# A change to a kernel

A Trainium2 kernel in raw Bass. Each change is traced through the code before it is run; then its result is given, and at the end why.

## The inputs

From the reference program:

~~~python
kernel_name = 'mk_adj_resnorm_d4_adj_r2_1a0648'
~~~

The reference program's inputs, by name, type and shape:

~~~text
x: float32 [3327, 64]
adj: float32 [3327, 3327]
L0_gnn_weights: float32 [4, 64, 64]
L0_gnn_bias: float32 [64]
L1_gnn_t: float32 [1]
L1_gnn_B: float32 [64, 64]
L1_gnn_W1: float32 [65, 128]
L1_gnn_b1: float32 [128]
L1_gnn_W2: float32 [128, 64]
L1_gnn_b2: float32 [64]
L2_gnn_weight: float32 [64, 64]
L2_gnn_bias: float32 [64]
L3_gnn_weight: float32 [64, 64]
L3_gnn_bias: float32 [64]
~~~

## The kernel

This version passes the check below. Parts that the changes do not touch are left out, as marked.

~~~python
import struct
from contextlib import ExitStack
import concourse.bass as bass
from concourse import mybir
F32 = mybir.dt.float32
BF16 = mybir.dt.bfloat16
U16 = mybir.dt.uint16
I32 = mybir.dt.int32
ALU = mybir.AluOpType
ACT = mybir.ActivationFunctionType
AX_X = mybir.AxisListType.X
P = 128
N = 3327
D = 64
NB = (N + P - 1) // P
NP = NB * P
HB = NB // 2
EPS = 1e-5
CHUNKS = [(0, 4), (4, 3), (7, 3), (10, 3)]
NC = len(CHUNKS)
PAIRS = NB // 2
assert sum(c for _, c in CHUNKS) == HB and NB % 2 == 0
CUT = 100
UNIT = 128
DIAG = 128
MASK_BIAS = float(UNIT * CUT - UNIT * DIAG)
UNSCALE = 2.0 ** 27
NEAR = 0.5
ROOT = 1.39459825
MID = -0.04442543
FAR = 1.32681359 ** 2
C3 = -0.40685946
TANH_CLIP = 1.0 - 1e-5
MIN_NORM = 1e-15
SMALL = 0.0625
SERIES = [1 / 11, 1 / 9, 1 / 7, 1 / 5, 1 / 3, 1.0]
COLS = {}
# ... lines 38 to 42 left out
NCONST = _at
SLOT = NB * P
STEP6 = 4
SLOTS6 = 8
FULL6 = NB // STEP6
REST6 = NB - FULL6 * STEP6
ON_POOL = [jb % 2 == 0 for jb in range(NB)]
NF = D + 3
KA, KB = 2 * D, D + 16
RING = 4
QUARTER = P // 4
S_RING = HB
AHEAD6 = 6
LN_STEPS = 11
ROOT_AT = (1, 21)
FIN_ALL = 13
RS_RING = 6
def rs_buf(s):
    return s % RS_RING
def rs_gap(s):
    return RS_RING if s >= RS_RING else next(d for d in range(1, HB + 1) if (s - d) % HB % RS_RING == s)
def bf16_parts(v):
    parts = []
    for _ in range(3):
# ... lines 67 to 71 left out
ROOT_PARTS = bf16_parts(struct.unpack("<f", struct.pack("<f", ROOT))[0])
def gnn_kernel(nc, a_blocks, xt, wcat, consts, tri, out):
    with ExitStack() as ctx:
        def sb(name, shape, dt=F32):
            return ctx.enter_context(nc.sbuf_tensor(name, shape, dt))
        def sem(name):
            return ctx.enter_context(nc.semaphore(name))
        slots = sb("slots", [P, HB * SLOT])
        REGION = NB * D
        work = sb("work", [P, 5 * REGION])
        cst = sb("cst", [P, NCONST])
        tri_sb = sb("tri_sb", [P, 3, P], BF16)
        stats = sb("stats", [P, NB, 6])
        small = sb("small", [P, 8, NB])
# ... lines 86 to 88 left out
        banks = ctx.enter_context(nc.psum_tensor("banks", [P, 8, 512], F32))
        hbias = cols[:, 9:10]
        def const(name, rows=P):
            a, b = COLS[name]
            return cst[0:rows, a:b]
# ... lines 94 to 96 left out
        xt_sb = slots[0:D + 1, (HB - 1) * SLOT:HB * SLOT]
        def words(a, n):
            return work[:, a:a + n]
        def region(n):
            return words((n + 1) * REGION, REGION)
        def halves(n):
            return region(n).rearrange("p (h w) -> p h w", h=2)
        def rows(n, h, s0, cnt):
            return halves(n)[:, h, s0 * D:(s0 + cnt) * D]
        def blocks(n):
            return region(n).rearrange("p (b c) -> p b c", c=D)
        doubled = words(0, REGION).rearrange("p (j c) -> p j c", c=D)
        wcat_sb = work[0:D + 1, 0:4 * D]
        u_all = words(REGION, 4 * REGION).rearrange("p (u b c) -> p u b c", u=4, c=D)
        XW3, XW2, XW1, XW0 = 0, 1, 2, 3
        X1, X2 = 1, 3
        yt_w = (512, 384)
        yt = [words(REGION + 512 * n, yt_w[n]) for n in range(2)]
        assert all(cnt * P <= yt_w[c % 2] for c, (_, cnt) in enumerate(CHUNKS))
        rsp = words(REGION + sum(yt_w), RS_RING * P).rearrange("p (b i) -> p b i", i=P)
        zx = words(0, 512).rearrange("p (b c) -> p b c", c=P)
        zxt = words(512, 512)
        ht = words(1024, 512)
        SPL_W = 3 * D // 2
        seven, ten = CHUNKS[2][0], CHUNKS[3][0]
        spl_at = {0: 3 * REGION, HB: 2 * REGION - seven * SPL_W, HB + seven: 3 * REGION + HB * SPL_W, HB + ten: 0}
        assert REGION + 512 + yt_w[1] + seven * SPL_W <= 2 * REGION and (HB + ten - seven) * SPL_W <= REGION
        assert sum(yt_w) + RS_RING * P <= REGION
        def split_of(j, cnt=1):
            first = max(b for b in spl_at if b <= j)
            return words(spl_at[first] + (j - first) * SPL_W, cnt * SPL_W).bitcast(BF16).rearrange("p (j c) -> p j c", c=3 * D)
        at = (HB - ten) * SPL_W
# ... lines 129 to 134 left out
        nf = words(0, NB * (D + 1)).rearrange("p (b c) -> p b c", c=D + 1)
        at = NB * (D + 1)
        v3 = words(at, REGION).rearrange("p (b c) -> p b c", c=D)
# ... lines 138 to 140 left out
        agg_flat = words(at + 512, 4 * D)
        tmp6 = words(at + 768, 4 * D).rearrange("p (b c) -> p b c", c=D)
        aggt = words(at + 1024, 2 * P)
        parts = words(at + 1280, 128).bitcast(BF16)[:, 0:NB * 9].rearrange("p (b c) -> p b c", c=9)
        ex = words(at + 1408, 512)
        assert at + 1920 <= (X2 + 1) * REGION
        x3 = blocks(X2)
        t8 = SLOTS6 * SLOT
        ua, ub, va, vb = (slots[0:k, t8 + n * SLOT // 2:t8 + (n + 1) * SLOT // 2].bitcast(BF16)
                          for n, k in enumerate((KA, KB, KA, KB)))
        nat_w = (KA + KB) // 2 * NB
        nu, nv = (slots[:, t8 + 2 * SLOT + n * nat_w:t8 + 2 * SLOT + (n + 1) * nat_w].bitcast(BF16)
                  .rearrange("p (b c) -> p b c", c=KA + KB) for n in range(2))
        assert 2 * nat_w <= 2 * SLOT
        st = [slots[:, t8 + 2 * SLOT + 512 * n:t8 + 2 * SLOT + 512 * (n + 1)] for n in range(S_RING)]
        sq = [slots[:, t8 + 4 * SLOT + 512 * n:t8 + 4 * SLOT + 512 * (n + 1)] for n in range(2)]
        assert 512 * S_RING <= 2 * SLOT
# ... lines 158 to 177 left out
        ln_c = sem("norm_chain")
        ve = sem("variance_ready")
# ... lines 180 to 191 left out
        nat = sem("features_ready")
        ft_t = sem("features_turned")
        ft_c = sem("features_copied")
        g_done = sem("forms_done")
        q_done = sem("squares_done")
        t_rdy = sem("weights_before_a")
        sd_rdy = sem("s_ready_vector")
# ... lines 199 to 204 left out
        e6, b6, z6, t6, c6, o6, y6 = (sem(f"ball_{n}") for n in (
            "sum_in_sbuf", "sum_turned", "agg_ready", "agg_turned", "turned_in_sbuf", "out", "out_read"))
        a_used = sem("pass5_chunk_used")
        th = sem("act_result_ready")
        vr = sem("act_input_ready")
        fin = sem("final_chain")
        stored = sem("stored")
        block = ctx.enter_context(nc.Block())
        @block.sync
        def _(sp):
            sp.dma_start(xt_sb, xt).then_inc(x_ld, 16)
            sp.dma_start(wcat_sb, wcat).then_inc(x_ld, 16)
            sp.dma_start(cst[:, :], consts).then_inc(c_ld, 16)
            sp.dma_start(tri_sb[:, :, :], tri).then_inc(c_ld, 16)
            for s in range(HB):
                if s == HB - 1:
                    sp.wait_ge(u_ps, NB)
                sp.dma_start(a_flat[:, s], a_blocks[HB + s]).then_inc(ld[s], 16)
            for c, (s0, cnt) in enumerate(CHUNKS):
                for s in range(s0, s0 + cnt):
                    sp.wait_ge(prod, c + 1)
                    sp.wait_ge(rs_sum, s + 1)
                    sp.dma_start(a_flat[:, s], a_blocks[s]).then_inc(ld[s], 16)
            with sp.Fori(2, 5) as g:
                for c, (s0, cnt) in enumerate(CHUNKS):
                    for s in range(s0, s0 + cnt):
                        sp.wait_ge(prod, g * (2 * NC) + (c + 1 - 2 * NC))
                        sp.wait_ge(rs_sum, HB + s + 1)
                        sp.dma_start(a_flat[:, s], a_blocks[((g + 1) % 2) * HB + s]).then_inc(ld[s], 16)
            for c, (s0, cnt) in enumerate(CHUNKS):
                for s in range(s0, s0 + cnt):
                    sp.wait_ge(ci, 2 * NB * (c + 1))
                    sp.dma_start(a_flat[:, s], a_blocks[s]).then_inc(ld[s], 16)
            wide = slots[:, 0:SLOTS6 * SLOT].rearrange("p (t w) -> p t w", t=2)
            with sp.Fori(2, FULL6) as t:
                sp.wait_ge(a_used, t - 1)
                src = a_blocks[0:FULL6 * STEP6].rearrange("(t b) p w -> t p b w", b=STEP6)
                sp.dma_start(wide[:, t % 2].rearrange("p (b w) -> p b w", b=STEP6), src[t]).then_inc(ld6, 16)
                sp.wait_ge(ld6, 16 * t - 16)
                sp.sem_inc(arrived, 1)
            sp.wait_ge(a_used, FULL6 - 1)
            sp.dma_start(a_flat[:, 0:REST6, :] if FULL6 % 2 == 0 else a_flat[:, STEP6:STEP6 + REST6, :],
                         a_blocks[FULL6 * STEP6:NB].rearrange("b p w -> p b w")).then_inc(ld6, 16)
            sp.wait_ge(ld6, 16 * (FULL6 - 1))
            sp.sem_inc(arrived, 1)
            sp.wait_ge(fin, FIN_ALL)
            full = N // P
            sp.dma_start(out[0:full * P].rearrange("(b p) c -> p b c", p=P), v3[:, 0:full, :]).then_inc(stored, 16)
            sp.dma_start(out[full * P:N], v3[0:N - full * P, full, :]).then_inc(stored, 16)
            sp.wait_ge(stored, 32)
        def a6(par, jb, cnt):
            return a_slot[:, par * STEP6:par * STEP6 + cnt, jb, :]
        def split(ap, cnt):
            return ap[:, 0:cnt * P].rearrange("p (b i) -> p b i", i=P)
        def over_chunks(eng, body):
            body(0, 0, STEP6, True, STEP6)
            with eng.Fori(0, FULL6 // 2 - 1) as pair:
                body(pair * 2 + 1, 1, STEP6, False, STEP6)
                body(pair * 2 + 2, 0, STEP6, False, STEP6)
            body(FULL6 - 1, 1, STEP6, False, REST6)
            body(FULL6, 0, REST6, False, 0)
        def form_bank(par, jb):
            return 4 + (par * NB + jb) % RING
        @block.gpsimd
        def _(pool):
            with pool.Fori(0, 6) as g:
                for s in range(HB):
                    pool.wait_ge(ld[s], 16 * g + 16)
                    pool.sem_inc(arrived, 1)
            pool.wait_ge(fl_i, 1)
            fast = pool.value_load(flag_i[0:1, 0:1], min_val=0, max_val=1)
            def weighted(t, par, cnt, first, nxt):
                for jb in range(NB):
                    if not ON_POOL[jb]:
                        continue
                    pool.wait_ge(arrived, t + (6 * HB - 1))
                    pool.wait_ge(t_rdy, t * NB + (RING + jb + 1))
                    s = split(st[jb % S_RING], cnt)
                    nc.gpsimd.tensor_tensor(s, s, a6(par, jb, cnt), ALU.mult).then_inc(sp_rdy, 1)
            with pool.If(fast != 0):
                over_chunks(pool, weighted)
            with pool.Else():
                pool.wait_ge(fl_i, 1)
        @block.tensor
        def _(pe):
# ... lines 290 to 326 left out
            def chunks_ready(signal, base):
                return {0: (signal, base + NC)} | {HB + s0: (signal, base + (NC + 1 + c)) for c, (s0, _) in enumerate(CHUNKS)}
            def last_chunk(c):
                return (c - 1) % NC
# ... lines 331 to 436 left out
            def aggregate(par, cnt, jb, s):
                side = jb % 2
                pe.matmul(banks[side * D:(side + 1) * D, par, 0:cnt * P], nf[:, jb, 0:D], s[:, 0:cnt * P],
                          start=(jb < 2), stop=(jb >= NB - 2))
            def last_column(cnt, jb, s):
                q = jb % 4
                pe.matmul(banks[q * QUARTER:(q + 1) * QUARTER, 3, 0:cnt * P], nf[:, jb, D + 1 - QUARTER:D + 1],
                          s[:, 0:cnt * P], start=(jb < 4), stop=(jb >= NB - 4)).then_inc(s_used, 1)
# ... lines 445 to 452 left out
            def turn6(t, cnt):
                pe.wait_ge(z6, t + 1)
                for i in range(cnt // 2):
                    last = pe.transpose(banks[:, 2, i * P:(i + 1) * P], agg_flat[:, i * P:(i + 1) * P], ident)
                last.then_inc(t6, 1)
# ... lines 458 to 463 left out
            def chunk_of(v, t, w):
                if isinstance(t, int):
                    return v[:, t * STEP6 * P:t * STEP6 * P + w]
                return v[:, 0:FULL6 * STEP6 * P].rearrange("p (t w) -> p t w", t=FULL6)[:, t, :]
            def forms(t, par, cnt, jb):
                pe.wait_ge(t_rdy, t * NB + (jb + 1))
                o = banks[:, form_bank(par, jb), 0:cnt * P]
                pe.matmul(o, ua[:, jb * P:(jb + 1) * P], chunk_of(va, t, cnt * P), start=True, stop=False)
                pe.matmul(o, ub[:, jb * P:(jb + 1) * P], chunk_of(vb, t, cnt * P), start=False, stop=True)\
                    .then_inc(g_done, 1)
            def near(t, par, cnt, first, nxt):
                for jb in range(NB):
                    if jb + AHEAD6 < NB:
                        forms(t, par, cnt, jb + AHEAD6)
                    elif nxt:
                        forms(t + 1, 1 - par, nxt, jb + AHEAD6 - NB)
                    if not first:
                        if jb == 5:
                            back6(t - 1, STEP6)
                        if jb == 12:
                            turn6(t - 1, STEP6)
                        if jb == 16:
                            out6(t - 1, STEP6)
                    if jb == 0:
                        pe.wait_ge(e6, t + 1)
                    done = sum(ON_POOL[:jb + 1])
                    if ON_POOL[jb]:
                        pe.wait_ge(sp_rdy, t * sum(ON_POOL) + done)
                    else:
                        pe.wait_ge(sd_rdy, t * (NB - sum(ON_POOL)) + (jb + 1 - done))
                    aggregate(par, cnt, jb, st[jb % S_RING])
                    if jb % 4 == 3 or jb == NB - 1:
                        if jb == 3:
                            pe.wait_ge(e6, t + 2)
                        for b in range(jb // 4 * 4, jb + 1):
                            last_column(cnt, b, st[b % S_RING])
            with pe.If(fast != 0):
                pe.wait_ge(nat, 1)
                turned = 0
                for src, off, k in ((nu, 0, KA), (nu, KA, KB), (nv, 0, KA), (nv, KA, KB)):
                    for b0 in range(0, NB, 8):
                        pe.wait_ge(ft_c, turned + 1)
                        for b in range(b0, min(b0 + 8, NB)):
                            last = pe.transpose(banks[0:k, 4 + turned % RING, :].bitcast(BF16)[:, (b - b0) * P:(b - b0 + 1) * P],
                                                src[:, b, off:off + k], tri_sb[:, 2, :])
                        last.then_inc(ft_t, 1)
                        turned += 1
                pe.wait_ge(ft_c, RING + turned)
                for jb in range(AHEAD6):
                    forms(0, 0, STEP6, jb)
                over_chunks(pe, near)
            with pe.Else():
                turned = 0
                for rnd in range(3):
                    pe.wait_ge(nat, rnd + 1)
                    for b0 in range(0, NB, 4):
                        pe.wait_ge(ft_c, turned + 1)
                        for b in range(b0, min(b0 + 4, NB)):
                            last = pe.transpose(banks[0:NF, 4 + turned % RING, (b - b0) * P:(b - b0 + 1) * P],
                                                gu[:, b, :], ident)
                        last.then_inc(ft_t, 1)
                        turned += 1
                pe.wait_ge(ft_c, RING + turned)
                def general(t, par, cnt, first, nxt):
                    for jb in range(NB):
                        pe.wait_ge(t_rdy, t * NB + (jb + RING))
                        for b, v in ((4, vt), (5, vt2)):
                            ins = pe.matmul(banks[:, b, 0:cnt * P], ut[:, jb * P:(jb + 1) * P], chunk_of(v, t, cnt * P),
                                            start=True, stop=True)
                        ins.then_inc(g_done, 1)
                        if not first:
                            if jb == 5:
# ... lines 536 to 550 left out
        def _(act):
# ... lines 552 to 560 left out
            def root(nb):
                act.activation(small[:, 3, 0:nb], small[:, 2, 0:nb], ACT.Sqrt).then_inc(rt, 1)
# ... lines 563 to 576 left out
            def tanh4(m, c):
                w = CHUNKS[c][1] * P
                act.wait_ge(h4, m + 1)
                act.activation(ht[:, 0:w], banks[:, 5, 0:w], ACT.Tanh, bias=hbias).then_inc(a4, 1)
# ... lines 581 to 601 left out
            with act.Fori(0, 2) as k:
                for c in range(NC):
                    for i in range(NB):
# ... lines 605 to 611 left out
                        if c == ROOT_AT[0] and i == ROOT_AT[1]:
                            with act.If(k != 0):
                                act.wait_ge(ve, 4 * NC + 1)
                                root(HB)
            sums5(2 * NC - 1, NC - 1)
            act.wait_ge(ve, 4 * NC + 2)
            root(HB)
            act.wait_ge(fl_i, 1)
            fast = act.value_load(flag_i[0:1, 0:1], min_val=0, max_val=1)
            def sums6(t, par, cnt):
                act.wait_ge(s_used, t * NB + (S_RING + NB))
                act.wait_ge(b6, t + 1)
                act.copy(ot[:, 0:cnt * P], banks[:, par, 0:cnt * P])
                act.copy(ex[:, 0:cnt * P], banks[:, 3, 0:cnt * P]).then_inc(e6, 1)
            def turned6(t, cnt):
                act.wait_ge(t6, t + 1)
                act.copy(aggt[:, 0:cnt // 2 * P], banks[:, 2, 0:cnt // 2 * P]).then_inc(c6, 1)
            def squares(t, par, cnt, first, nxt):
                for jb in range(NB):
                    w = cnt * P
                    act.wait_ge(g_done, t * NB + (jb + 1))
                    act.wait_ge(t_rdy, t * NB + (jb + RING - 1))
                    act.activation(sq[jb % 2][:, 0:w], banks[:, form_bank(par, jb), 0:w], ACT.Square,
                                   bias=cols[:, 10:11]).then_inc(q_done, 1)
                    if not first and jb == AHEAD6:
                        sums6(t - 1, 1 - par, STEP6)
                    if not first and jb == 19:
                        turned6(t - 1, STEP6)
            with act.If(fast != 0):
                turned = 0
                for dst, k in ((ua, KA), (ub, KB), (va, KA), (vb, KB)):
                    for b0 in range(0, NB, 8):
                        if turned % 2 == 0:
                            w = min(8, NB - b0) * P
                            act.wait_ge(ft_t, turned + 1)
                            act.wait_ge(ft_c, turned + RING)
                            act.copy(dst[:, b0 * P:b0 * P + w], banks[0:k, 4 + turned % RING, :].bitcast(BF16)[:, 0:w])\
                                .then_inc(ft_c, 1)
                        turned += 1
                over_chunks(act, squares)
            with act.Else():
                turned = 0
                for dst in (ut, vt, vt2):
                    for b0 in range(0, NB, 4):
                        w = min(4, NB - b0) * P
                        act.wait_ge(ft_t, turned + 1)
                        act.copy(dst[:, b0 * P:b0 * P + w], banks[0:NF, 4 + turned % RING, 0:w]).then_inc(ft_c, 1)
                        turned += 1
                def general(t, par, cnt, first, nxt):
                    with act.Fori(0, NB) as jb:
                        w = cnt * P
                        it = t * NB + jb
                        act.wait_ge(gv, 2 * it + 1)
                        act.activation(gen[3][:, 0:w], gen[2][:, 0:w], ACT.Sqrt).then_inc(ga, 1)
                        act.wait_ge(gv, 2 * it + 2)
                        act.activation(gen[5][:, 0:w], gen[4][:, 0:w], ACT.Ln, bias=1.0, scale=1.0)
# ... lines 668 to 675 left out
                            with act.Else():
                                act.wait_ge(fl_i, 1)
                over_chunks(act, general)
            sums6(FULL6, FULL6 % 2, REST6)
            turned6(FULL6, REST6)
            act.wait_ge(vr, 1)
            act.activation(small[:, 1, :], small[:, 0, :], ACT.Sqrt).then_inc(th, 1)
            act.wait_ge(vr, 2)
            act.activation(small[:, 5, :], small[:, 4, :], ACT.Tanh).then_inc(th, 1)
            act.wait_ge(ve, 4 * NC + 3)
            root(NB)
        @block.vector
        def _(dve):
            linked = [0]
            def chain(ins):
                linked[0] += 1
                ins.then_inc(link, 1)
                dve.wait_ge(link, linked[0])
            for s, n in ((u_sb, 1), (y_rdy, 2), (bk, 2), (freed, 2), (c4, 1), (a4, 1), (y4, 2), (c_done, 3), (w_rdy, RING),
# ... lines 695 to 710 left out
            def natural(c):
                return banks[:, 2 + c % 2, 0:CHUNKS[c][1] * D]
            def pass0(n, k, c):
                dve.wait_ge(bk, n + 3)
                o = rows(XW2, (k + 1) % 2, *CHUNKS[c])
                dve.scalar_tensor_tensor(o, natural(c), 2.0, o, ALU.mult, ALU.add).then_inc(freed, 1)
# ... lines 717 to 735 left out
            def norm(*args):
                for _ in norm_parts(*args):
                    pass
            def norm_parts(y, x, base, nb, roots):
                n = [0]
                def step(ins):
                    n[0] += 1
                    ins.then_inc(ln_c, 1)
                    dve.wait_ge(ln_c, base + n[0])
                def col(i):
                    return stats[:, 0:nb, i]
                mean, dif, var, std, rec = (small[:, i, 0:nb] for i in (0, 1, 2, 3, 4))
                dve.tensor_tensor(mean, col(1), col(4), ALU.add)
                dve.tensor_tensor(dif, col(1), col(4), ALU.subtract)
                step(dve.tensor_tensor(var, col(2), col(5), ALU.add))
                step(dve.tensor_scalar(mean, mean, 0.5, None, ALU.mult))
                step(dve.tensor_tensor(dif, dif, dif, ALU.mult))
                step(dve.scalar_tensor_tensor(var, dif, D / 4.0, var, ALU.mult, ALU.add))
                step(dve.tensor_scalar(var, var, 0.25 / D, EPS / 4, ALU.mult, ALU.add))
                dve.sem_inc(ve, 1)
                yield
                step(dve.tensor_tensor(x, y, mean.unsqueeze(2).to_broadcast([P, nb, D]), ALU.subtract))
                yield
                dve.wait_ge(rt, roots + 1)
                step(dve.reciprocal(rec, std))
                step(dve.tensor_tensor(rec, rec, var, ALU.mult))
                step(dve.tensor_tensor(std, std, rec, ALU.add))
                step(dve.reciprocal(rec, std))
                yield
                step(dve.tensor_tensor(x, x, rec.unsqueeze(2).to_broadcast([P, nb, D]), ALU.mult))
                assert n[0] == LN_STEPS
            def stats_of(ap, s0, cnt):
                for s in range(s0, s0 + cnt):
                    last = dve.bn_stats(stats[:, s, :], ap[:, (s - s0) * D:(s - s0 + 1) * D])
                return last
            def by_block(ap):
                return ap.rearrange("p (s c) -> p s c", c=D)
# ... lines 773 to 835 left out
            def squares_of(h, first, n, buf):
                b = h * HB + first
                chain(dve.tensor_tensor(by_block(buf), x3[:, b:b + n, :], x3[:, b:b + n, :], ALU.mult))
                chain(dve.tensor_reduce(nrm[:, b:b + n], by_block(buf), AX_X, ALU.add))
# ... lines 840 to 901 left out
            def factors():
                chain(dve.tensor_tensor(g1, g1, beta, ALU.mult))
                chain(dve.tensor_scalar(g1, g1, cols[:, 4:5], None, ALU.mult))
                chain(dve.tensor_tensor(bg1, bb, g1, ALU.mult))
            def some(t, cnt, ap, width):
                if isinstance(t, int):
                    return ap[:, t * STEP6 * width:(t * STEP6 + cnt) * width]
                return ap[:, 0:FULL6 * STEP6 * width].rearrange("p (t w) -> p t w", t=FULL6)[:, t, :]
            GATHER = 7
            def gather6(t, cnt):
                n = [0]
                def step(ins):
                    n[0] += 1
                    ins.then_inc(gl, 1)
                    dve.wait_ge(gl, t * GATHER + n[0])
                x = by_block(some(t, cnt, region(X2), D))
                o = banks[:, 2, 0:cnt * (D + 1)].rearrange("p (b c) -> p b c", c=D + 1)
                tmp, e = tmp6[:, 0:cnt, :], cols[:, 4:4 + cnt]
                dve.wait_ge(b6, t + 2)
                step(dve.tensor_tensor(tmp, o[:, :, 0:D], x, ALU.mult))
                step(dve.tensor_reduce(e, tmp, AX_X, ALU.add))
                step(dve.scalar_tensor_tensor(e, e, -2.0, o[:, :, D], ALU.mult, ALU.add))
                step(dve.tensor_tensor(e, e, some(t, cnt, g1, 1), ALU.mult))
                step(dve.tensor_tensor(tmp, x, e.unsqueeze(2).to_broadcast([P, cnt, D]), ALU.mult))
                step(dve.tensor_tensor(agg[:, 0:cnt, :], o[:, :, 0:D],
                                       some(t, cnt, bg1, 1).unsqueeze(2).to_broadcast([P, cnt, D]), ALU.mult))
                step(dve.tensor_tensor(agg[:, 0:cnt, :], agg[:, 0:cnt, :], tmp, ALU.subtract))
                dve.sem_inc(z6, 1)
                assert n[0] == GATHER
            def read6(t, cnt):
                dve.wait_ge(o6, t + 1)
                dve.tensor_tensor(by_block(some(t, cnt, words(NB * (D + 1), REGION), D)), by_block(banks[:, 2, 0:cnt * D]),
                                  const("lb3").unsqueeze(1).to_broadcast([P, cnt, D]), ALU.add).then_inc(y6, 1)
            def near(t, par, cnt, first, nxt):
                def times_a(jb):
                    s = split(st[jb % S_RING], cnt)
                    dve.wait_ge(arrived, t + (6 * HB - 1))
                    dve.wait_ge(t_rdy, t * NB + (RING + jb + 1))
                    dve.tensor_tensor(s, s, a6(par, jb, cnt), ALU.mult).then_inc(sd_rdy, 1)
                for jb in range(NB):
                    w = cnt * P
                    dve.wait_ge(q_done, t * NB + (jb + 1))
                    dve.wait_ge(s_used, t * NB + (jb + 1))
                    dve.scalar_tensor_tensor(st[jb % S_RING][:, 0:w], sq[jb % 2][:, 0:w], FAR,
                                             banks[:, form_bank(par, jb), 0:w], ALU.add, ALU.mult).then_inc(t_rdy, 1)
                    if jb and not ON_POOL[jb - 1]:
                        times_a(jb - 1)
                    if jb == NB - 1 and not ON_POOL[jb]:
                        times_a(jb)
                    if not first:
                        if jb == 3:
                            dve.wait_ge(sd_rdy, t * (NB - sum(ON_POOL)))
                            dve.wait_ge(sp_rdy, t * sum(ON_POOL))
                            dve.sem_inc(a_used, 1)
                        if jb == 12:
                            gather6(t - 1, STEP6)
                        if jb == 23:
                            read6(t - 1, STEP6)
            with dve.If(fast != 0):
                saved = linked[0]
                xb = nf[:, :, 0:D]
                chain(dve.tensor_copy(nu[:, :, 0:D], xb))
                dve.tensor_copy(nu[:, :, D:2 * D], nu[:, :, 0:D])
                chain(dve.tensor_tensor(nu[:, :, KA:KA + D], xb, nu[:, :, 0:D], ALU.subtract))
                dve.tensor_scalar(nv[:, :, 0:D], nu[:, :, 0:D], -2.0, None, ALU.mult)
                dve.tensor_scalar(nv[:, :, D:2 * D], nu[:, :, KA:KA + D], -2.0, None, ALU.mult)
                dve.tensor_scalar(nv[:, :, KA:KA + D], nu[:, :, 0:D], -2.0, None, ALU.mult)
                r = tmp6.rearrange("p b c -> p (b c)")[:, 0:NB]
                for at_, src in ((0, nb_), (3, beta)):
                    chain(dve.tensor_copy(parts[:, :, at_], src))
                    chain(dve.tensor_tensor(r, src, parts[:, :, at_], ALU.subtract))
                    chain(dve.tensor_copy(parts[:, :, at_ + 1], r))
                    chain(dve.tensor_tensor(parts[:, :, at_ + 2], r, parts[:, :, at_ + 1], ALU.subtract))
                chain(dve.tensor_copy(parts[:, :, 6:9], parts[:, :, 0:3]))
                ex = KA + D
                for i, (a, b) in enumerate(((0, 0), (0, 1), (1, 0), (1, 1), (0, 2), (2, 0))):
                    dve.tensor_copy(nu[:, :, ex + i:ex + i + 7:6], parts[:, :, a:a + 4:3])
                    dve.tensor_copy(nv[:, :, ex + i:ex + i + 7:6], parts[:, :, 3 + b:3 + b + 4:3])
                dve.memset(nu[:, :, ex + 12:ex + 15], 1.0)
                dve.memset(nu[:, :, ex + 15:ex + 16], 0.0)
                for i, part in enumerate(ROOT_PARTS):
                    dve.memset(nv[:, :, ex + 12 + i:ex + 13 + i], -part)
                dve.memset(nv[:, :, ex + 15:ex + 16], 0.0).then_inc(nat, 1)
                factors()
                turned = 0
                for dst, k in ((ua, KA), (ub, KB), (va, KA), (vb, KB)):
                    for b0 in range(0, NB, 8):
                        if turned % 2 == 1:
                            w = min(8, NB - b0) * P
                            dve.wait_ge(ft_t, turned + 1)
                            dve.wait_ge(ft_c, turned + RING)
                            dve.tensor_copy(dst[:, b0 * P:b0 * P + w], banks[0:k, 4 + turned % RING, :].bitcast(BF16)[:, 0:w])\
                                .then_inc(ft_c, 1)
                        turned += 1
                over_chunks(dve, near)
                linked[0], saved = saved, linked[0]
            with dve.Else():
                NT = (NB + 3) // 4
                chain(dve.memset(gu[:, :, D + 1:D + 3], 1.0))
                chain(dve.tensor_copy(gu[:, :, 0:D], x3))
                dve.tensor_copy(gu[:, :, D], nrm).then_inc(nat, 1)
                dve.wait_ge(ft_c, RING + NT)
                chain(dve.memset(gu[:, :, D + 2:D + 3], 0.0))
                chain(dve.memset(gu[:, :, D:D + 1], 1.0))
                dve.tensor_scalar(gu[:, :, 0:D], x3, -2.0, None, ALU.mult)
                dve.tensor_copy(gu[:, :, D + 1], nrm).then_inc(nat, 1)
                dve.wait_ge(ft_c, RING + 2 * NT)
                chain(dve.memset(gu[:, :, D + 1:D + 2], 1.0))
                dve.tensor_copy(gu[:, :, D], nrm).then_inc(nat, 1)
                factors()
                KG = 26
# ... lines 1013 to 1017 left out
                        def step(ins):
                            n[0] += 1
                            ins.then_inc(gc, 1)
                            dve.wait_ge(gc, it * KG + n[0])
# ... lines 1022 to 1061 left out
                            with dve.Else():
                                dve.wait_ge(fl_i, 1)
                over_chunks(dve, general)
            gather6(FULL6, REST6)
            read6(FULL6, REST6)
            nf_ = [0]
            def fstep(ins):
                nf_[0] += 1
                ins.then_inc(fin, 1)
                dve.wait_ge(fin, nf_[0])
            dve.wait_ge(y6, FULL6 + 1)
            sqo = nf[:, :, 0:D]
            ss, root, rec, vn, tanh = (small[:, i, :] for i in (0, 1, 2, 4, 5))
            fstep(dve.tensor_tensor(sqo, v3, v3, ALU.mult))
            fstep(dve.tensor_reduce(ss, sqo, AX_X, ALU.add))
            dve.sem_inc(vr, 1)
            dve.wait_ge(th, 1)
            fstep(dve.tensor_scalar(root, root, MIN_NORM, None, ALU.max))
            fstep(dve.reciprocal(rec, root))
            fstep(dve.tensor_tensor(rec, rec, ss, ALU.mult))
            fstep(dve.tensor_tensor(vn, rec, root, ALU.add))
            fstep(dve.tensor_scalar(vn, vn, 0.5, MIN_NORM, ALU.mult, ALU.max))
            dve.sem_inc(vr, 1)
            fstep(dve.reciprocal(rec, vn))
            dve.wait_ge(th, 2)
            fstep(dve.tensor_tensor(rec, rec, tanh, ALU.mult))
            fstep(dve.tensor_tensor(v3, v3, rec.unsqueeze(2).to_broadcast([P, NB, D]), ALU.mult))
            fstep(dve.tensor_tensor(v3, v3, x3, ALU.add))
            fstep(stats_of(words(NB * (D + 1), REGION), 0, NB))
            norm(v3, v3, (4 * NC + 2) * LN_STEPS, NB, 4 * NC + 2)
            dve.sem_inc(fin, 1)
            assert nf_[0] + 1 == FIN_ALL
def kernel(**inputs):
    import numpy as np
    import ml_dtypes
    import concourse.bacc as _bacc
    from concourse import mybir as _mybir
    from concourse.bass_utils import run_bass_kernel_spmd as _run
    g = {k: np.ascontiguousarray(v) for k, v in inputs.items()}
    f32 = np.float32
    adj = np.zeros((NP, NP), f32)
    adj[:N, :N] = g["adj"]
    a_blocks = np.ascontiguousarray(adj.reshape(NB, P, NB, P).transpose(0, 3, 2, 1)).reshape(NB, P, NB * P)
    xt = np.zeros((D + 1, NP), f32)
    xt[:D, :N] = g["x"].T
    xt[D] = 1.0
    w = g["L0_gnn_weights"]
    wcat = np.zeros((D + 1, 4 * D), f32)
    for i, k in enumerate((3, 2, 1, 0)):
        wcat[:D, i * D:(i + 1) * D] = w[k]
    wcat[D, 3 * D:] = g["L0_gnn_bias"]
    consts = np.zeros((P, NCONST), f32)
    def put(name, a, row=0, col=0):
        first = COLS[name][0] + col
        consts[row:row + a.shape[0], first:first + a.shape[1]] = a
    put("ident", np.eye(P, dtype=f32))
    for half in (0, D):
        put("lw3", g["L3_gnn_weight"], half, half)
    put("sel", (np.arange(P) % QUARTER == QUARTER - 1).astype(f32)[:, None])
    for half in (0, D):
        put("fold", np.eye(D, dtype=f32), half)
        put("bt", g["L1_gnn_B"].T, half)
        put("lw2", g["L2_gnn_weight"], half)
    put("qb", g["L1_gnn_B"].T)
    put("qb", np.eye(D, dtype=f32), D)
    put("w1", g["L1_gnn_W1"][:D], D)
    put("w2", g["L1_gnn_W2"])
    for name, key in (("b2", "L1_gnn_b2"), ("lb2", "L2_gnn_bias"), ("lb3", "L3_gnn_bias")):
        put(name, np.repeat(g[key][None], P, 0))
    put("tcol", np.repeat(g["L1_gnn_t"][None], P, 0))
    put("w1t", g["L1_gnn_W1"][D][:, None])
    put("b1", g["L1_gnn_b1"][:, None])
    put("valid", (np.arange(P) < N - (NB - 1) * P).astype(f32)[:, None])
    put("one", np.ones((P, 1), f32))
    k, j = np.indices((P, P))
    t0 = np.where(k > j, -UNIT, 0) + np.where(k == j, UNIT * DIAG, 0)
    t1 = -UNIT - t0
    tri = np.stack([t0, t1, np.eye(P)], 1).astype(ml_dtypes.bfloat16)
    nc = _bacc.Bacc("TRN2", target_bir_lowering=False, num_devices=1)
    arrays = {"a_blocks": a_blocks, "xt": xt, "wcat": wcat, "consts": consts, "tri": tri}
    args = [nc.dram_tensor(n, a.shape, _mybir.dt.from_np(a.dtype), kind="ExternalInput").ap() for n, a in arrays.items()]
    args.append(nc.dram_tensor("out", (N, D), _mybir.dt.float32, kind="ExternalOutput").ap())
    gnn_kernel(nc, *args)
    r = _run(nc, [arrays], core_ids=[0])
    return r.results[0]["out"]
~~~

## The check

Each version is built for the chip and then run in the instruction-level simulator with its race detector on. The run must end, and the outputs must be finite and agree with the reference within bounds. A version can fail by a data race, a semaphore race, a deadlock, NaN or inf, wrong values, a read of memory that it has not written, or a refusal by the build. The simulator fills memory that was never written with NaN and refuses most reads of bytes that still belong to an earlier tile.

## Change 1, to the kernel above

~~~diff
--- before.py
+++ after.py
@@ -16,7 +16,7 @@
 NP = NB * P
 HB = NB // 2
 EPS = 1e-5
-CHUNKS = [(0, 4), (4, 3), (7, 3), (10, 3)]
+CHUNKS = [(0, 3), (3, 4), (7, 3), (10, 3)]
 NC = len(CHUNKS)
 PAIRS = NB // 2
 assert sum(c for _, c in CHUNKS) == HB and NB % 2 == 0
@@ -49,13 +49,16 @@
 ON_POOL = [jb % 2 == 0 for jb in range(NB)]
 NF = D + 3
 KA, KB = 2 * D, D + 16
+HALF_NAT = KB + D
 RING = 4
 QUARTER = P // 4
+EARLY_CHUNK = FULL6 - 1
 S_RING = HB
 AHEAD6 = 6
 LN_STEPS = 11
 ROOT_AT = (1, 21)
-FIN_ALL = 13
+FIN_STEPS = 13
+EARLY = (FULL6 - 2) * STEP6
 RS_RING = 6
 def rs_buf(s):
     return s % RS_RING
@@ -110,9 +113,8 @@
         u_all = words(REGION, 4 * REGION).rearrange("p (u b c) -> p u b c", u=4, c=D)
         XW3, XW2, XW1, XW0 = 0, 1, 2, 3
         X1, X2 = 1, 3
-        yt_w = (512, 384)
-        yt = [words(REGION + 512 * n, yt_w[n]) for n in range(2)]
-        assert all(cnt * P <= yt_w[c % 2] for c, (_, cnt) in enumerate(CHUNKS))
+        yt_w = [max(cnt for _, cnt in CHUNKS[n::2]) * P for n in range(2)]
+        yt = [words(REGION, yt_w[0]), words(REGION + yt_w[0], yt_w[1])]
         rsp = words(REGION + sum(yt_w), RS_RING * P).rearrange("p (b i) -> p b i", i=P)
         zx = words(0, 512).rearrange("p (b c) -> p b c", c=P)
         zxt = words(512, 512)
@@ -120,7 +122,7 @@
         SPL_W = 3 * D // 2
         seven, ten = CHUNKS[2][0], CHUNKS[3][0]
         spl_at = {0: 3 * REGION, HB: 2 * REGION - seven * SPL_W, HB + seven: 3 * REGION + HB * SPL_W, HB + ten: 0}
-        assert REGION + 512 + yt_w[1] + seven * SPL_W <= 2 * REGION and (HB + ten - seven) * SPL_W <= REGION
+        assert REGION + sum(yt_w) + seven * SPL_W <= 2 * REGION and (HB + ten - seven) * SPL_W <= REGION
         assert sum(yt_w) + RS_RING * P <= REGION
         def split_of(j, cnt=1):
             first = max(b for b in spl_at if b <= j)
@@ -141,17 +143,21 @@
         agg_flat = words(at + 512, 4 * D)
         tmp6 = words(at + 768, 4 * D).rearrange("p (b c) -> p b c", c=D)
         aggt = words(at + 1024, 2 * P)
-        parts = words(at + 1280, 128).bitcast(BF16)[:, 0:NB * 9].rearrange("p (b c) -> p b c", c=9)
-        ex = words(at + 1408, 512)
-        assert at + 1920 <= (X2 + 1) * REGION
+        parts = words(at + 1280, NB * 6).bitcast(BF16).rearrange("p (b c) -> p b c", c=12)
+        ex = words(at + 1440, 512)
+        assert 1280 + NB * 6 <= 1440 and at + 1952 <= (X2 + 1) * REGION
         x3 = blocks(X2)
+        SQUARES_AT = at + 1952
+        assert SQUARES_AT + EARLY * D <= (X2 + 1) * REGION
         t8 = SLOTS6 * SLOT
         ua, ub, va, vb = (slots[0:k, t8 + n * SLOT // 2:t8 + (n + 1) * SLOT // 2].bitcast(BF16)
                           for n, k in enumerate((KA, KB, KA, KB)))
-        nat_w = (KA + KB) // 2 * NB
-        nu, nv = (slots[:, t8 + 2 * SLOT + n * nat_w:t8 + 2 * SLOT + (n + 1) * nat_w].bitcast(BF16)
-                  .rearrange("p (b c) -> p b c", c=KA + KB) for n in range(2))
-        assert 2 * nat_w <= 2 * SLOT
+        nat_w = NB * HALF_NAT
+        natural_f = slots[:, t8 + 2 * SLOT:t8 + 2 * SLOT + nat_w].bitcast(BF16).rearrange("p (b u c) -> p b u c", u=2, c=HALF_NAT)
+        nu, nv = natural_f[:, :, 0, :], natural_f[:, :, 1, :]
+        tiles5 = ((va, nu, 0, KA, -2.0), (ub, nu, D, KB, 1.0), (ua, nv, 0, KA, 1.0), (vb, nv, D, KB, -2.0))
+        turns5 = [(b0, tile) for b0 in range(0, NB, 8) for tile in tiles5]
+        assert nat_w <= 2 * SLOT
         st = [slots[:, t8 + 2 * SLOT + 512 * n:t8 + 2 * SLOT + 512 * (n + 1)] for n in range(S_RING)]
         sq = [slots[:, t8 + 4 * SLOT + 512 * n:t8 + 4 * SLOT + 512 * (n + 1)] for n in range(2)]
         assert 512 * S_RING <= 2 * SLOT
@@ -192,6 +198,7 @@
         nat = sem("features_ready")
         ft_t = sem("features_turned")
         ft_c = sem("features_copied")
+        ft_v = sem("features_copied_vector")
         g_done = sem("forms_done")
         q_done = sem("squares_done")
         t_rdy = sem("weights_before_a")
@@ -247,11 +254,13 @@
                          a_blocks[FULL6 * STEP6:NB].rearrange("b p w -> p b w")).then_inc(ld6, 16)
             sp.wait_ge(ld6, 16 * (FULL6 - 1))
             sp.sem_inc(arrived, 1)
-            sp.wait_ge(fin, FIN_ALL)
-            full = N // P
-            sp.dma_start(out[0:full * P].rearrange("(b p) c -> p b c", p=P), v3[:, 0:full, :]).then_inc(stored, 16)
-            sp.dma_start(out[full * P:N], v3[0:N - full * P, full, :]).then_inc(stored, 16)
-            sp.wait_ge(stored, 32)
+            by_rows = out[0:(NB - 1) * P].rearrange("(b p) c -> p b c", p=P)
+            sp.wait_ge(fin, FIN_STEPS)
+            sp.dma_start(by_rows[:, 0:EARLY, :], v3[:, 0:EARLY, :]).then_inc(stored, 16)
+            sp.wait_ge(fin, 2 * FIN_STEPS)
+            sp.dma_start(by_rows[:, EARLY:, :], v3[:, EARLY:NB - 1, :]).then_inc(stored, 16)
+            sp.dma_start(out[(NB - 1) * P:N], v3[0:N - (NB - 1) * P, NB - 1, :]).then_inc(stored, 16)
+            sp.wait_ge(stored, 48)
         def a6(par, jb, cnt):
             return a_slot[:, par * STEP6:par * STEP6 + cnt, jb, :]
         def split(ap, cnt):
@@ -263,6 +272,8 @@
                 body(pair * 2 + 2, 0, STEP6, False, STEP6)
             body(FULL6 - 1, 1, STEP6, False, REST6)
             body(FULL6, 0, REST6, False, 0)
+        def is_early(t):
+            return isinstance(t, int) and t == EARLY_CHUNK
         def form_bank(par, jb):
             return 4 + (par * NB + jb) % RING
         @block.gpsimd
@@ -499,16 +510,15 @@
                             last_column(cnt, b, st[b % S_RING])
             with pe.If(fast != 0):
                 pe.wait_ge(nat, 1)
-                turned = 0
-                for src, off, k in ((nu, 0, KA), (nu, KA, KB), (nv, 0, KA), (nv, KA, KB)):
-                    for b0 in range(0, NB, 8):
-                        pe.wait_ge(ft_c, turned + 1)
-                        for b in range(b0, min(b0 + 8, NB)):
-                            last = pe.transpose(banks[0:k, 4 + turned % RING, :].bitcast(BF16)[:, (b - b0) * P:(b - b0 + 1) * P],
-                                                src[:, b, off:off + k], tri_sb[:, 2, :])
-                        last.then_inc(ft_t, 1)
-                        turned += 1
-                pe.wait_ge(ft_c, RING + turned)
+                for n, (b0, (_, src, off, k, _)) in enumerate(turns5):
+                    if n >= 4:
+                        pe.wait_ge(*((ft_c, RING + n // 2 - 1) if n % 2 == 0 else (ft_v, n // 2 - 1)))
+                    for b in range(b0, min(b0 + 8, NB)):
+                        last = pe.transpose(banks[0:k, n % 4, :].bitcast(BF16)[:, (b - b0) * P:(b - b0 + 1) * P],
+                                            src[:, b, off:off + k], tri_sb[:, 2, :])
+                    last.then_inc(ft_t, 1)
+                pe.wait_ge(ft_c, RING + len(turns5) // 2)
+                pe.wait_ge(ft_v, len(turns5) // 2)
                 for jb in range(AHEAD6):
                     forms(0, 0, STEP6, jb)
                 over_chunks(pe, near)
@@ -626,7 +636,17 @@
             def turned6(t, cnt):
                 act.wait_ge(t6, t + 1)
                 act.copy(aggt[:, 0:cnt // 2 * P], banks[:, 2, 0:cnt // 2 * P]).then_inc(c6, 1)
+            def final_acts(nth, nb):
+                act.wait_ge(vr, 2 * nth + 1)
+                act.activation(small[:, 1, 0:nb], small[:, 0, 0:nb], ACT.Sqrt).then_inc(th, 1)
+                yield
+                act.wait_ge(vr, 2 * nth + 2)
+                act.activation(small[:, 5, 0:nb], small[:, 4, 0:nb], ACT.Tanh).then_inc(th, 1)
+                yield
+                act.wait_ge(ve, 4 * NC + (3 + nth))
+                root(nb)
             def squares(t, par, cnt, first, nxt):
+                early = final_acts(0, EARLY)
                 for jb in range(NB):
                     w = cnt * P
                     act.wait_ge(g_done, t * NB + (jb + 1))
@@ -637,17 +657,14 @@
                         sums6(t - 1, 1 - par, STEP6)
                     if not first and jb == 19:
                         turned6(t - 1, STEP6)
+                    if is_early(t) and jb in (7, 9, 20):
+                        next(early, None)
             with act.If(fast != 0):
-                turned = 0
-                for dst, k in ((ua, KA), (ub, KB), (va, KA), (vb, KB)):
-                    for b0 in range(0, NB, 8):
-                        if turned % 2 == 0:
-                            w = min(8, NB - b0) * P
-                            act.wait_ge(ft_t, turned + 1)
-                            act.wait_ge(ft_c, turned + RING)
-                            act.copy(dst[:, b0 * P:b0 * P + w], banks[0:k, 4 + turned % RING, :].bitcast(BF16)[:, 0:w])\
-                                .then_inc(ft_c, 1)
-                        turned += 1
+                for n, (b0, (dst, _, _, k, factor)) in enumerate(turns5):
+                    if n % 2 == 0:
+                        w = min(8, NB - b0) * P
+                        act.wait_ge(ft_t, n + 1)
+                        act.mul(dst[:, b0 * P:b0 * P + w], banks[0:k, n % 4, :].bitcast(BF16)[:, 0:w], factor).then_inc(ft_c, 1)
                 over_chunks(act, squares)
             with act.Else():
                 turned = 0
@@ -676,14 +693,12 @@
                             with act.Else():
                                 act.wait_ge(fl_i, 1)
                 over_chunks(act, general)
+                for _ in final_acts(0, EARLY):
+                    pass
             sums6(FULL6, FULL6 % 2, REST6)
             turned6(FULL6, REST6)
-            act.wait_ge(vr, 1)
-            act.activation(small[:, 1, :], small[:, 0, :], ACT.Sqrt).then_inc(th, 1)
-            act.wait_ge(vr, 2)
-            act.activation(small[:, 5, :], small[:, 4, :], ACT.Tanh).then_inc(th, 1)
-            act.wait_ge(ve, 4 * NC + 3)
-            root(NB)
+            for _ in final_acts(1, NB - EARLY):
+                pass
         @block.vector
         def _(dve):
             linked = [0]
@@ -932,7 +947,44 @@
                 dve.wait_ge(o6, t + 1)
                 dve.tensor_tensor(by_block(some(t, cnt, words(NB * (D + 1), REGION), D)), by_block(banks[:, 2, 0:cnt * D]),
                                   const("lb3").unsqueeze(1).to_broadcast([P, cnt, D]), ALU.add).then_inc(y6, 1)
+            def final_parts(b0, nb, nth, transformed):
+                n = [nth * FIN_STEPS]
+                def step(ins):
+                    n[0] += 1
+                    ins.then_inc(fin, 1)
+                    dve.wait_ge(fin, n[0])
+                ss, root, rec, vn, tanh = (small[:, i, 0:nb] for i in (0, 1, 2, 4, 5))
+                v, x = v3[:, b0:b0 + nb, :], x3[:, b0:b0 + nb, :]
+                v_flat = words(NB * (D + 1) + b0 * D, nb * D)
+                dve.wait_ge(y6, transformed)
+                sqo = by_block(words(SQUARES_AT, nb * D))
+                step(dve.tensor_tensor(sqo, v, v, ALU.mult))
+                yield
+                step(dve.tensor_reduce(ss, sqo, AX_X, ALU.add))
+                dve.sem_inc(vr, 1)
+                yield
+                dve.wait_ge(th, 2 * nth + 1)
+                step(dve.tensor_scalar(root, root, MIN_NORM, None, ALU.max))
+                step(dve.reciprocal(rec, root))
+                step(dve.tensor_tensor(rec, rec, ss, ALU.mult))
+                step(dve.tensor_tensor(vn, rec, root, ALU.add))
+                step(dve.tensor_scalar(vn, vn, 0.5, MIN_NORM, ALU.mult, ALU.max))
+                dve.sem_inc(vr, 1)
+                yield
+                step(dve.reciprocal(rec, vn))
+                dve.wait_ge(th, 2 * nth + 2)
+                step(dve.tensor_tensor(rec, rec, tanh, ALU.mult))
+                step(dve.tensor_tensor(v, v, rec.unsqueeze(2).to_broadcast([P, nb, D]), ALU.mult))
+                yield
+                step(dve.tensor_tensor(v, v, x, ALU.add))
+                yield
+                step(stats_of(v_flat, 0, nb))
+                yield
+                yield from norm_parts(v, v, (4 * NC + 2 + nth) * LN_STEPS, nb, 4 * NC + 2 + nth)
+                dve.sem_inc(fin, 1)
+                assert n[0] + 1 == (nth + 1) * FIN_STEPS
             def near(t, par, cnt, first, nxt):
+                early = final_parts(0, EARLY, 0, FULL6 - 2)
                 def times_a(jb):
                     s = split(st[jb % S_RING], cnt)
                     dve.wait_ge(arrived, t + (6 * HB - 1))
@@ -957,42 +1009,40 @@
                             gather6(t - 1, STEP6)
                         if jb == 23:
                             read6(t - 1, STEP6)
+                    if is_early(t) and jb in (4, 6, 8, 10, 14, 16, 18, 20, 22, 24):
+                        next(early, None)
+                if is_early(t):
+                    assert next(early, None) is None
             with dve.If(fast != 0):
                 saved = linked[0]
                 xb = nf[:, :, 0:D]
                 chain(dve.tensor_copy(nu[:, :, 0:D], xb))
+                dve.tensor_copy(nv[:, :, 0:D], nu[:, :, 0:D])
                 dve.tensor_copy(nu[:, :, D:2 * D], nu[:, :, 0:D])
-                chain(dve.tensor_tensor(nu[:, :, KA:KA + D], xb, nu[:, :, 0:D], ALU.subtract))
-                dve.tensor_scalar(nv[:, :, 0:D], nu[:, :, 0:D], -2.0, None, ALU.mult)
-                dve.tensor_scalar(nv[:, :, D:2 * D], nu[:, :, KA:KA + D], -2.0, None, ALU.mult)
-                dve.tensor_scalar(nv[:, :, KA:KA + D], nu[:, :, 0:D], -2.0, None, ALU.mult)
+                chain(dve.tensor_tensor(nv[:, :, D:2 * D], xb, nu[:, :, 0:D], ALU.subtract))
                 r = tmp6.rearrange("p b c -> p (b c)")[:, 0:NB]
                 for at_, src in ((0, nb_), (3, beta)):
                     chain(dve.tensor_copy(parts[:, :, at_], src))
                     chain(dve.tensor_tensor(r, src, parts[:, :, at_], ALU.subtract))
                     chain(dve.tensor_copy(parts[:, :, at_ + 1], r))
                     chain(dve.tensor_tensor(parts[:, :, at_ + 2], r, parts[:, :, at_ + 1], ALU.subtract))
-                chain(dve.tensor_copy(parts[:, :, 6:9], parts[:, :, 0:3]))
-                ex = KA + D
+                dve.tensor_scalar(parts[:, :, 6:9], parts[:, :, 3:6], -0.5, None, ALU.mult)
+                chain(dve.tensor_scalar(parts[:, :, 9:12], parts[:, :, 0:3], -0.5, None, ALU.mult))
                 for i, (a, b) in enumerate(((0, 0), (0, 1), (1, 0), (1, 1), (0, 2), (2, 0))):
-                    dve.tensor_copy(nu[:, :, ex + i:ex + i + 7:6], parts[:, :, a:a + 4:3])
-                    dve.tensor_copy(nv[:, :, ex + i:ex + i + 7:6], parts[:, :, 3 + b:3 + b + 4:3])
-                dve.memset(nu[:, :, ex + 12:ex + 15], 1.0)
-                dve.memset(nu[:, :, ex + 15:ex + 16], 0.0)
+                    dve.tensor_copy(nu[:, :, KA + i:KA + i + 7:6], parts[:, :, a:a + 4:3])
+                    dve.tensor_copy(nv[:, :, KA + i:KA + i + 7:6], parts[:, :, 6 + b:6 + b + 4:3])
+                dve.memset(nu[:, :, KA + 12:KA + 15], 1.0)
+                dve.memset(nu[:, :, KA + 15:KA + 16], 0.0)
                 for i, part in enumerate(ROOT_PARTS):
-                    dve.memset(nv[:, :, ex + 12 + i:ex + 13 + i], -part)
-                dve.memset(nv[:, :, ex + 15:ex + 16], 0.0).then_inc(nat, 1)
+                    dve.memset(nv[:, :, KA + 12 + i:KA + 13 + i], part / 2)
+                dve.memset(nv[:, :, KA + 15:KA + 16], 0.0).then_inc(nat, 1)
+                for n, (b0, (dst, _, _, k, factor)) in enumerate(turns5):
+                    if n % 2 == 1:
+                        w = min(8, NB - b0) * P
+                        dve.wait_ge(ft_t, n + 1)
+                        dve.tensor_scalar(dst[:, b0 * P:b0 * P + w], banks[0:k, n % 4, :].bitcast(BF16)[:, 0:w],
+                                          factor, None, ALU.mult).then_inc(ft_v, 1)
                 factors()
-                turned = 0
-                for dst, k in ((ua, KA), (ub, KB), (va, KA), (vb, KB)):
-                    for b0 in range(0, NB, 8):
-                        if turned % 2 == 1:
-                            w = min(8, NB - b0) * P
-                            dve.wait_ge(ft_t, turned + 1)
-                            dve.wait_ge(ft_c, turned + RING)
-                            dve.tensor_copy(dst[:, b0 * P:b0 * P + w], banks[0:k, 4 + turned % RING, :].bitcast(BF16)[:, 0:w])\
-                                .then_inc(ft_c, 1)
-                        turned += 1
                 over_chunks(dve, near)
                 linked[0], saved = saved, linked[0]
             with dve.Else():
@@ -1062,35 +1112,12 @@
                             with dve.Else():
                                 dve.wait_ge(fl_i, 1)
                 over_chunks(dve, general)
+                for _ in final_parts(0, EARLY, 0, FULL6 - 2):
+                    pass
             gather6(FULL6, REST6)
             read6(FULL6, REST6)
-            nf_ = [0]
-            def fstep(ins):
-                nf_[0] += 1
-                ins.then_inc(fin, 1)
-                dve.wait_ge(fin, nf_[0])
-            dve.wait_ge(y6, FULL6 + 1)
-            sqo = nf[:, :, 0:D]
-            ss, root, rec, vn, tanh = (small[:, i, :] for i in (0, 1, 2, 4, 5))
-            fstep(dve.tensor_tensor(sqo, v3, v3, ALU.mult))
-            fstep(dve.tensor_reduce(ss, sqo, AX_X, ALU.add))
-            dve.sem_inc(vr, 1)
-            dve.wait_ge(th, 1)
-            fstep(dve.tensor_scalar(root, root, MIN_NORM, None, ALU.max))
-            fstep(dve.reciprocal(rec, root))
-            fstep(dve.tensor_tensor(rec, rec, ss, ALU.mult))
-            fstep(dve.tensor_tensor(vn, rec, root, ALU.add))
-            fstep(dve.tensor_scalar(vn, vn, 0.5, MIN_NORM, ALU.mult, ALU.max))
-            dve.sem_inc(vr, 1)
-            fstep(dve.reciprocal(rec, vn))
-            dve.wait_ge(th, 2)
-            fstep(dve.tensor_tensor(rec, rec, tanh, ALU.mult))
-            fstep(dve.tensor_tensor(v3, v3, rec.unsqueeze(2).to_broadcast([P, NB, D]), ALU.mult))
-            fstep(dve.tensor_tensor(v3, v3, x3, ALU.add))
-            fstep(stats_of(words(NB * (D + 1), REGION), 0, NB))
-            norm(v3, v3, (4 * NC + 2) * LN_STEPS, NB, 4 * NC + 2)
-            dve.sem_inc(fin, 1)
-            assert nf_[0] + 1 == FIN_ALL
+            for _ in final_parts(EARLY, NB - EARLY, 1, FULL6 + 1):
+                pass
 def kernel(**inputs):
     import numpy as np
     import ml_dtypes
~~~

### Trace

1. Hunks in order.
- CHUNKS becomes (0,3),(3,4),(7,3),(10,3).
- New constants: HALF_NAT = 80+64 = 144, EARLY_CHUNK = 5, EARLY = 16, FIN_STEPS = 13.
- `yt_w` is now derived from CHUNKS.
- `parts` widens to 12 per block, `ex` moves, and SQUARES_AT is new.
- nu and nv are repacked into `natural_f`, with `tiles5` and `turns5` as tables.
- Semaphore `ft_v` is new.
- SP stores the output in three DMAs.
- PE turns into banks 0-3. ACT and DVE copy with a factor.
- `final_acts` and `final_parts` split the tail, and the first 16 blocks are finished inside chunk 5.

2. Geometry. NB = 26, HB = 13, REGION = 1664, SLOT = 3328, FULL6 = 6, REST6 = 2. `yt_w` = [384, 512], so the sum is 896 as before. yt spans 1664..2560, rsp spans 2560..3328, and the splits of HB start at 3328-672 = 2656. The 4-block chunk now has c%2 = 1 and gets 512 words, so it fits. `seven` and `ten` stay 7 and 10, so `spl_at` is unchanged. The SP loops iterate CHUNKS generically. `product`, `features4` and `row_sums` are left out, so their use of chunk widths cannot be followed; the printed helpers all take `CHUNKS[c]`.

3. Work layout. Does the scratch collide? v3 is 1690..3354, and with `at` past v3 = 3354 (its update is left out) `parts` is 4634..4790, `ex` is 4794..5306 and SQUARES_AT is 5306. With 16*64 words it ends at 6330, below 6656 where x3 begins. The second part needs only 640 words. nf at 0..1690 is still a PE operand during chunk 5, and the squares no longer go there; the new `sqo = by_block(words(SQUARES_AT, nb * D))` keeps them apart.

4. Packing. natural_f is 26*144 = 3744 words, viewed as 26*2*144 bf16, which is below 6656. Per block nu = [hi, hi, ex_u16] and nv = [hi, lo, ex_v16]. The tiles are va = -2[hi,hi], ua = [hi,lo], ub = [hi, ex_u], vb = -2[lo, ex_v]. The sum of ua·va and ub·vb is -2(hi·hi + lo·hi + hi·lo) - 2 ex_u·ex_v. The earlier terms were the same three products with u and v carrying the low part.

5. Are the extras scaled correctly? parts 6:9 = -0.5 beta and 9:12 = -0.5 nb. `nv[KA+i]` takes 6+b and KA+i+6 takes 9+b, with b up to 2 giving column 11, inside 12. After the factor -2 these are beta_b and nb_b, as before. The root column holds part/2, and times -2 that is -part. The powers of two are exact in bf16. Columns KA+12..KA+15 end at 143 of 144. All 16 extra columns of both are written, and the last memset raises `nat`.

6. DVE writes before `nat`. nv's first half reads nu after a `chain`. parts 6:9 and 9:12 read columns whose last writes were chained. The 6:9 write has no chain of its own, but the next instruction is chained, and the Trainium skill states that VectorE's queue is strict FIFO and that one intervening DVE op removes the stale read. The copies into nv come after that.

7. Turns. There are 16 turns in banks n%4. n = 4 waits ft_c ≥ RING+1 = 5, which is the initial 4 plus ACT's n = 0, so bank 0 is free. n = 5 waits ft_v ≥ 1, which is DVE's n = 1. n = 9 waits ft_v ≥ 3 (n = 1,3,5), so bank 1 is free. n = 15 waits ft_v ≥ 6, which is n = 11. The final waits are 12 and 8, eight copies each. The initial value of ft_c is in a cut list, but the old final wait `RING + turned` fixes it at RING. ft_v has only DVE increments, so neither count can be met by a mixed order.

8. Turns 0-3 have no wait. Could ACT or DVE still read banks 0-3 from pass 5? PE first waits `nat`. DVE raises it after its own earlier work. ACT's last earlier PSUM reads precede `root(HB)` in its FIFO queue, and DVE needs rt to finish the norm that produces x3 and xb. So the order reaches PE through rt and nat. The first aggregate into bank 0 comes after both final waits, so the turn copies are finished.

9. Operand rules. Transposes write bf16, 8*128*2 = 2048 bytes, one bank. ACT and DVE read bf16 from PSUM and write bf16 to SBUF; narrow reads are allowed and no narrow PSUM write by these engines is added. Partitions are 128 or 80 from 0. ACT takes the KA tiles va and ua, DVE ub and vb. PE transposes read natural_f, which st overlays; st's first write needs q_done, which needs forms, which PE issues after the turns.

10. `factors()` moves after the copies. It reads beta and cols[4], and gather6 first overwrites cols[4:8] in chunk 1. It still precedes every gather.

11. Generator count. `final_parts` yields six times and norm_parts three. The tenth `next`, at jb 24, runs the last multiply and the closing increment. Ten jb values are listed. Steps: square 1, reduce 2, five to 7, reciprocal 8, two to 10, add 11, stats 12, closing increment 13. The second part runs 14..26. Norm steps are 11 each from (4NC+2)*11 and (4NC+3)*11.

12. Deadlock in chunk 5? DVE jb 4 waits y6 ≥ 4: reads of chunks 0..3 were done by chunk 4, jb 23, and give exactly 16 blocks. DVE jb 6 raises vr = 1; ACT waits for it after jb 7. DVE jb 8 waits th 1 and raises vr 2; ACT waits after jb 9. DVE jb 10 waits th 2. DVE jb 18 raises ve; ACT's root follows jb 20; DVE jb 22 waits rt. Each DVE segment before an ACT wait needs only earlier work of ACT, such as an earlier q_done: jb 6 needs q 6, jb 8 needs q 8, jb 18 needs q 18. turned6(4) at ACT jb 19 needs PE turn6 at jb 12 and DVE gather6 at jb 12; neither waits for ACT past 19. No cycle.

13. Clobbering of `small`. The early part writes columns 0:16 of rows 0..4, ACT rows 1, 3 and 5. g1 and bg1 have cut definitions; yet gathers remaining at that point read only columns 16 and up, so even an alias there would do no harm. The second part starts after the first part's rt wait, so ACT has finished reading.

14. Stores. fin ≥ 13 releases v3 blocks 0..15, which DVE no longer writes: read6(4) and later touch blocks 16 and up. fin ≥ 26 releases blocks 16..24 and 127 rows of block 25 (3327-3200). stored reaches 48. The Else branches pair `final_acts(0, EARLY)` with `final_parts(0, EARLY, ...)`, so counts agree on that path too.

15. Weighing. No fault was found on printed lines. The riskiest access is the unguarded first four turns into banks 0-3, closed by `pe.wait_ge(nat, 1)` behind DVE's rt wait; the remaining doubt is the left-out code that depends on CHUNKS. The forecast is a pass.

Verdict before the run: it passes the check (chance of passing: 82 in 100).

### Result

The version passed the check.

## Why change 1 passed

A near version failed with a data race:

~~~text
RaceCondition: Single-core race (core 0)
WRITE(work) without proper synchronization with prior op READ(work) that updates stored to 16, but this WRITE only waited on stored >= 0. The prior op is SDMA packets on HWDGE queue of SP (qSPDynamicHW) engines 0,1,2,3,4,5,6,7,8,9,10,11,12,13,14,15 (#87 on engine 0).
Prior Instruction I-307 :  SP DMACopy wait:S[final_chain]>=12 out=[dt.float32@out_set:[[64, 128], [8192, 16], [1, 64]]] in=[dt.float32@work_set+1690:[[8320, 128], [64, 16], [1, 64]]] queue=qSPDynamicHW mode=Copy oob_is_err=True cce_op=AluOpType.bypass single_packet=False ant_dge_precooked=True  update:S[stored]+=16
[cut]
~~~

From that version to this one:

~~~diff
--- before.py
+++ after.py
@@ -58,5 +58,5 @@
 LN_STEPS = 11
 ROOT_AT = (1, 21)
-FIN_STEPS = 12
+FIN_STEPS = 13
 EARLY = (FULL6 - 2) * STEP6
 RS_RING = 6
@@ -982,5 +982,6 @@
                 yield
                 yield from norm_parts(v, v, (4 * NC + 2 + nth) * LN_STEPS, nb, 4 * NC + 2 + nth)
-                dve.sem_inc(fin, FIN_STEPS * (nth + 1) - n[0])
+                dve.sem_inc(fin, 1)
+                assert n[0] + 1 == (nth + 1) * FIN_STEPS
             def near(t, par, cnt, first, nxt):
                 early = final_parts(0, EARLY, 0, FULL6 - 2)
~~~

The easiest place to break was the moment at which SP may store a part of `v3`. `final_parts` makes 12 `step` increments of `fin`, the last on `stats_of`. After that `norm_parts(v, v, ...)` still writes `v`, by the subtract and the last multiply, and counts those on `ln_c`, not on `fin`. The passing version raises `fin` once more after them with `dve.sem_inc(fin, 1)`, and `FIN_STEPS = 13` makes SP wait for that increment. The closing increments are 13 and 26; the assert ties the constant to the count.

In the near version `FIN_STEPS = 12`, so `FIN_STEPS * (nth + 1) - n[0]` is 12 - 12 = 0, and 24 - 24 = 0 for the second part. SP's wait `final_chain >= 12` is met by the statistics step, before the norm. The message shows the early store, 16 blocks from `work_set+1690`, as the prior READ, and a WRITE to work that had waited only for `stored >= 0`. The writer is not named; likely it is the norm's subtract into `v`.

The rule comes from the code and the message: a reader's count must be reachable only after the last write of what it is to read, and any later write to those bytes must be ordered after the reader.

The trace in hindsight. The forecast was right. Steps 11 and 14 decided it: 12 counted steps plus "closing increment 13", and stores at 13 and 26, recounted and true. Step 15 called the first four turns the riskiest access; the near run instead broke at the `fin` count, which step 11 had already closed.

Steps 2, 3, 7, 8 and 13 lean on left-out lines: uses of chunk widths, the update of `at`, the initial `ft_c`, the earlier norm, and the place of `g1` and `bg1`. The pass settles the doubt about CHUNKS for the simulator only; behaviour on a chip is not run.

To carry over. When a store is moved to an earlier semaphore count, list every later write to the stored bytes, including those counted on another semaphore, and check that the awaited count is reached only after the last of them, save those that belong to a later value and wait for the store.
